# A change to a kernel

A Trainium2 kernel in Tile for eight cores. Each change is traced through the code before it is run; then its result is given, and at the end why.

## The inputs

From the reference program:

~~~python
kernel_name = 'mk_decoder_preln_d1_seqx_r4_75b89a'
~~~

The reference program's inputs, by name, type and shape, before any split over the cores:

~~~text
x: bfloat16 [4, 512, 512]
ctx_1024: bfloat16 [4, 512, 256]
L0_attn_Wq: bfloat16 [512, 2048]
L0_attn_Wk: bfloat16 [512, 128]
L0_attn_Wv: bfloat16 [512, 128]
L0_attn_Wo: bfloat16 [2048, 512]
L0_xattn_in_proj_w: bfloat16 [512, 256]
L0_xattn_conv_w: bfloat16 [512, 1, 4]
L0_xattn_conv_b: bfloat16 [512]
L0_xattn_x_proj_w: bfloat16 [48, 512]
L0_xattn_dt_proj_w: bfloat16 [512, 16]
L0_xattn_dt_proj_b: bfloat16 [512]
L0_xattn_A_log: bfloat16 [512, 16]
L0_xattn_D: bfloat16 [512]
L0_ffn_gate_w: bfloat16 [32, 512]
L0_ffn_gate_bias: bfloat16 [32]
L0_ffn_fc1_w: bfloat16 [256, 512]
L0_ffn_fc2_w: bfloat16 [512, 256]
L0_ffn_w1: bfloat16 [32, 256, 256]
L0_ffn_w2: bfloat16 [32, 256, 256]
L0_ffn_shared_up_w: bfloat16 [1024, 512]
L0_ffn_shared_down_w: bfloat16 [512, 1024]
~~~

## The kernel

This version passes the check below.

~~~python
from contextlib import ExitStack
import numpy as np
import ml_dtypes
import concourse.bass as bass
from concourse import mybir
from concourse.libnrt import get_dma_mask_from_physical, logical_to_physical_core_id
F32 = mybir.dt.float32
BF = mybir.dt.bfloat16
F16 = mybir.dt.float16
I32 = mybir.dt.int32
AF = mybir.ActivationFunctionType
ALU = mybir.AluOpType
PSUM = bass.MemoryType.PSUM
POOL = mybir.EngineType.Pool
PAIR = ("core_a", "core_b")
ALL = ("core_a", "core_b", "hbm")
SCALE = float(1.0 / np.sqrt(128.0))
def input_shard_spec():
    return {
        "x": (PAIR, None, None),
        "ctx_1024": (PAIR, None, None),
        "L0_ffn_w1": (ALL, None, None),
        "L0_ffn_w2": (ALL, None, None),
        "L0_ffn_shared_up_w": (ALL, None),
        "L0_ffn_shared_down_w": (None, ALL),
    }
def _route(arm, peer):
    src = arm.logical
    dst = src - src % 8 + peer
    ps = logical_to_physical_core_id(src)
    pd = logical_to_physical_core_id(dst)
    return pd % 8, arm.pa.rid, get_dma_mask_from_physical(ps, pd)
def _consts():
    eye = np.eye(128, dtype=np.float32)
    mk = np.zeros((2, 128, 2, 128), np.float32)
    mk[0, :, 0] = eye
    mk[1, :, 1] = eye
    ic = np.zeros((128, 160), np.float32)
    ic[:, 0:128] = eye
    for n in range(32):
        ic[16 + n, 128 + n] = 1
        ic[80 + n, 128 + n] = 1
    return mk, ic
def _sz(dt):
    return 4 if dt == F32 else 2
def kernel(tc, ins, outs):
    nc = tc.nc
    out = outs[0]
    x = ins["x"]
    ctx = ins["ctx_1024"]
    W = {k.split("_", 2)[2] if k.startswith("L0_") else k: v for k, v in ins.items()}
    bf = ml_dtypes.bfloat16
    mk_np, ic_np = _consts()
    hS = nc.sync.partition_id() % 2
    own = bass.ds(hS, 1)
    oth = bass.ds(1 - hS, 1)
    hV = nc.vector.partition_id() % 2
    ownV = bass.ds(hV, 1)
    with ExitStack() as st:
        P = st.enter_context(tc.tile_pool(name="P", bufs=1))
        PS = st.enter_context(tc.tile_pool(name="PS", bufs=1, space=PSUM))
        DR = st.enter_context(tc.tile_pool(name="DR", bufs=1, space=bass.MemoryType.DRAM))
        nm = [0]
        def T(shape, dt, name, off, bufs=1):
            return P.tile(shape, dt, name=name, tag=name, bufs=bufs, offset=off)
        class Region:
            def __init__(self, base, size):
                self.p, self.end = base, base + size
            def __call__(self, shape, dt, name, bufs=1):
                n = _sz(dt) * int(np.prod(shape[1:]))
                n = (n + 31) // 32 * 32
                off = self.p
                self.p += n * bufs
                assert self.p <= self.end, (name, self.p, self.end)
                if bufs > 1:
                    return lambda: T(shape, dt, name, off, bufs)
                return T(shape, dt, name, off)
        def ps(tag, bufs, shape=(128, 512), dt=F32):
            nm[0] += 1
            return PS.tile(list(shape), dt, name=f"{tag}{nm[0]}", tag=tag, bufs=bufs)
        K = 1024
        base = [0]
        def region(size):
            size = int(size)
            r = base[0]
            base[0] += size
            return r, size
        cst = region(106.75 * K)
        rW, rA, rE, rM, rD, rX = (region(k * K) for k in (16, 16, 27, 10, 24, 8))
        C = Region(*cst)
        every = C([128, 8, 5120], BF, "every")
        gpar = C([128, 2, 2, 128], F32, "gpar")
        xdr = C([112, 512], F32, "xdr")
        gath = nc.dram_tensor("gath", [2, 8, 128, 512], BF).ap()
        cc = st.enter_context(
            tc.collective(
                replica_groups=[list(range(8))],
                shared_outs=[every[:], gpar[:], xdr[:], gath],
                sems=6,
            )
        )
        s_w, s_x, s_g, s_o = cc.sems[0], cc.sems[1], cc.sems[2:4], cc.sems[4:6]
        def cnt(src, dst):
            return bin(get_dma_mask_from_physical(
                logical_to_physical_core_id(src), logical_to_physical_core_id(dst)
            )).count("1")
        def pair_send(dst, srcs, sem, lat):
            for arm in tc.SwitchCoreId([POOL], n=128):
                r = arm.logical % 8
                tp, rid, mask = _route(arm, r ^ 1)
                cc.remote_dma(
                    dst, srcs[r % 2], remote_sem=sem, pid=tp, routing_id=rid, dma_engine_mask=mask
                )
                cc.wait_inc(sem, cnt(arm.logical ^ 1, arm.logical), acquire=[dst], expected_ns=lat)
        A = Region(rD[0] + 4 * K, 28 * K)
        D = Region(*rD)
        xnT = D([128, 4, 512], F16, "xnT")
        inw = A([128, 2, 256], BF, "inw")
        ctx_sb = A([128, 4, 256], BF, "ctx_sb")
        idc = C([128, 160], BF, "idc")
        xs = C([128, 2, 2, 512], BF, "xs")
        cw = C([128, 2, 4], BF, "cw")
        cb = C([128, 2], BF, "cb")
        xpw = A([48, 2, 128], BF, "xpw")
        dtw = C([128, 2, 112], BF, "dtw")
        dtb = C([128, 2], BF, "dtb")
        dpar = C([128, 2], BF, "dpar")
        alog = C([128, 2, 16], BF, "alog")
        wk = A([128, 4, 128], BF, "wk")
        wv = A([128, 4, 128], BF, "wv")
        nc.vector.memset(dtw[:], 0.0)
        blocks = lambda k, pat: W[k].rearrange(pat, two=2, p=128)[own]
        nc.scalar.dma_start(out=ctx_sb[:], in_=ctx[0].rearrange("(b p) m -> p b m", p=128))
        nc.scalar.dma_start(out=idc[:], in_=nc.inline_tensor(ic_np.astype(bf), name="c_id")[:, :])
        nc.sync.dma_start(out=inw[:], in_=blocks("in_proj_w", "(j two p) d -> two p j d"))
        nc.sync.dma_start(out=cw[:], in_=blocks("conv_w", "(j two p) o t -> two p j (o t)"))
        xv = x[0].rearrange("(j two p) d -> p j two d", two=2, p=128)
        for j in range(2):
            nc.scalar.dma_start(out=xs[:, j], in_=xv[:, j])
        nc.sync.dma_start(out=xpw[:], in_=blocks("x_proj_w", "r (j two p) -> two r j p"))
        nc.sync.dma_start(out=alog[:], in_=blocks("A_log", "(j two p) n -> two p j n"))
        nc.sync.dma_start(out=cb[:], in_=blocks("conv_b", "(j two p) -> two p j"))
        nc.sync.dma_start(out=dtw[:, :, 0:16], in_=blocks("dt_proj_w", "(j two p) r -> two p j r"))
        nc.sync.dma_start(out=dtb[:], in_=blocks("dt_proj_b", "(j two p) -> two p j"))
        nc.sync.dma_start(out=dpar[:], in_=blocks("D", "(j two p) -> two p j"))
        nc.sync.dma_start(out=wk[:], in_=W["Wk"].rearrange("(k p) e -> p k e", p=128))
        nc.sync.dma_start(out=wv[:], in_=W["Wv"].rearrange("(k p) e -> p k e", p=128))
        w1n = T([128, 4, 2, 256], BF, "w1n", rA[0] + 8 * K)
        w2n = T([128, 4, 2, 256], BF, "w2n", rA[0] + 12 * K)
        upn = T([128, 4, 128], BF, "upn", rA[0] + 5 * K)
        dnn = T([128, 4, 128], BF, "dnn", rA[0] + 6 * K)
        xn = T([128, 4, 512], F16, "xn", rE[0] + 18 * K)
        gb = C([128, 32], BF, "gb")
        mk = C([128, 2, 128], F32, "mk")
        WQ = W["Wq"].rearrange("(k p) e -> p k e", p=128)
        def wload(name, slot, src):
            t = T([128, 4, 512], BF, name, slot)
            nc.sync.dma_start(out=t[:], in_=src)
            return t
        WO = W["Wo"].rearrange("(k p) e -> p k e", p=128)
        nc.sync.dma_start(out=w1n[:], in_=W["w1"].rearrange("e (a p) l -> p e a l", p=128))
        nc.sync.dma_start(out=w2n[:], in_=W["w2"].rearrange("e (a p) l -> p e a l", p=128))
        nc.sync.dma_start(out=upn[:], in_=W["shared_up_w"].rearrange("p (k d) -> p k d", k=4))
        nc.sync.dma_start(out=dnn[:], in_=W["shared_down_w"].rearrange("(k p) i -> p k i", p=128))
        fc1n = T([128, 2, 512], BF, "fc1n", rA[0])
        fc2n = T([128, 4, 256], BF, "fc2n", rA[0] + 2 * K)
        gwn = T([32, 512], BF, "gwn", rA[0] + 4 * K)
        nc.sync.dma_start(out=fc1n[:], in_=W["fc1_w"].rearrange("(a p) d -> p a d", p=128))
        nc.sync.dma_start(out=fc2n[:], in_=W["fc2_w"].rearrange("(a p) d -> p a d", p=128))
        nc.sync.dma_start(out=gwn[:], in_=W["gate_w"][:, :])
        wqs = [wload(f"wq{k}", rW[0] + 4 * K * k, WQ[:, :, 512 * k : 512 * (k + 1)]) for k in (0, 1)]
        nc.sync.dma_start(out=gb[:], in_=W["gate_bias"][:].unsqueeze(0).to_broadcast([128, 32]))
        nc.sync.dma_start(out=mk[:], in_=nc.inline_tensor(mk_np, name="c_mk")[own])
        fc1T = C([128, 4, 256], BF, "fc1T")
        fc2T = C([128, 2, 512], BF, "fc2T")
        gwT = C([128, 4, 32], BF, "gwT")
        xdp = T([112, 512], F32, "xdp", rW[0] + 8 * K)
        st.enter_context(tc.manual_schedule(engines={
            mybir.EngineType.PE, mybir.EngineType.Activation, mybir.EngineType.DVE, POOL,
            mybir.EngineType.SP,
        }))
        V = nc.vector
        warm = T([128, 512], BF, "warm", rE[0] + 25 * K)
        V.memset(warm[:], 0.0)
        idb = idc[:, 0:128]
        idh = C([128, 128], F16, "idh")
        idf = C([128, 128], F32, "idf")
        cbf = C([128, 2], F32, "cbf")
        cwf = C([128, 2, 4], F32, "cwf")
        mhalf = C([128, 1], F32, "mhalf")
        V.memset(mhalf[:], -0.5)
        ctxT = [A([128, 512], BF, f"ctxT{m}") for m in range(2)]
        inT = A([128, 2, 256], BF, "inT")
        u = C([128, 2, 512], F32, "u")
        xh = A([128, 2, 515], BF, "xh")
        xl = A([128, 2, 515], BF, "xl")
        uh = A([128, 2, 512], BF, "uh")
        ul = A([128, 2, 512], BF, "ul")
        xpT = A([128, 2, 112], BF, "xpT")
        xd32 = A([112, 512], F32, "xd32")
        diag = A([128, 8, 128], BF, "diag")
        va = C([128, 4, 129], F16, "va")
        nc.gpsimd.memset(xh[:, :, 0:3], 0.0)
        nc.gpsimd.memset(xl[:, :, 0:3], 0.0)
        nc.gpsimd.memset(xpT[:], 0.0)
        nc.gpsimd.memset(va[:, :, 128:129], 1.0)
        def pe_busy(n):
            t = ps("y", 1)
            for _ in range(n):
                nc.tensor.matmul(t[:], lhsT=warm[:, 0:128], rhs=warm[:], start=True, stop=True)
        pe_busy(8)
        for m in range(2):
            t = ps("m", 3, (128, 512), BF)
            for b in range(4):
                nc.tensor.transpose(
                    t[:, b * 128 : (b + 1) * 128], ctx_sb[:, b, m * 128 : (m + 1) * 128], idb
                )
            (V.tensor_copy if m else nc.scalar.copy)(ctxT[m][:], t[:])
        t = ps("m", 3, (128, 2, 256), BF)
        for m in range(2):
            for b in range(2):
                nc.tensor.transpose(
                    t[:, m, b * 128 : (b + 1) * 128], inw[:, b, m * 128 : (m + 1) * 128], idb
                )
        V.tensor_copy(inT[:], t[:])
        pe_busy(4)
        xin = []
        for e in range(2):
            p = ps("bc", 2)
            xin.append(p)
            for k in range(2):
                nc.tensor.matmul(
                    p[:], lhsT=inT[:, k, e * 128 : (e + 1) * 128], rhs=ctxT[k][:],
                    start=(k == 0), stop=(k == 1),
                )
        pe_busy(2)
        V.tensor_copy(cwf[:], cw[:])
        nc.scalar.copy(xh[:, 0, 3:515], xin[0][:])
        nc.scalar.copy(xh[:, 1, 3:515], xin[1][:])
        for k in range(4):
            V.tensor_scalar(diag[:, k, :], idb, cwf[:, 0, k : k + 1], None, ALU.mult)
        nc.gpsimd.tensor_tensor(
            diag[:, 4:8], idb.unsqueeze(1).to_broadcast([128, 4, 128]),
            cwf[:, 1].unsqueeze(2).to_broadcast([128, 4, 128]), ALU.mult,
        )
        nc.gpsimd.tensor_copy(idf[:], idb)
        for e in range(2):
            V.tensor_tensor(xl[:, e, 3:515], xin[e][:], xh[:, e, 3:515], ALU.subtract)
        aexp = C([128, 2, 16], F32, "aexp")
        nc.scalar.activation(aexp[:], alog[:], AF.Exp)
        V.tensor_copy(cbf[:], cb[:])
        tx = ps("m", 3, (128, 2, 64), BF)
        for e in range(2):
            nc.tensor.transpose(tx[:, e, 0:48], xpw[:, e, :], idb[0:48, 0:48])
        qs = [ps("S", 2), ps("S", 2)]
        for e in range(2):
            i = 0
            for s in (xh, xl):
                for k in range(4):
                    nc.tensor.matmul(
                        qs[e][:], lhsT=diag[:, e * 4 + k, :], rhs=s[:, e, k : k + 512],
                        start=(i == 0), stop=(i == 7),
                    )
                    i += 1
            nc.scalar.activation(u[:, e, :], qs[e][:], AF.Silu, bias=cbf[:, e : e + 1])
        V.tensor_copy(xpT[:, :, 0:48], tx[:, :, 0:48])
        V.tensor_copy(xpT[:, :, 64:112], tx[:, :, 0:48])
        V.tensor_copy(idh[:], idb)
        f_s6 = C([128, 6], F32, "s6", 4)
        f_mv = C([128, 2], F32, "mv", 4)
        f_rs = C([128, 1], F32, "rs", 4)
        def ln_stats(src):
            s6, mv, rs = f_s6(), f_mv(), f_rs()
            V.bn_stats(s6[:], src)
            V.bn_aggr(mv[:], s6[:])
            V.tensor_scalar(mv[:, 1:2], mv[:, 1:2], 1e-5, None, ALU.add)
            nc.gpsimd.tensor_tensor(rs[:], mv[:, 1:2], mhalf[:], ALU.pow)
            return mv, rs
        LX = [(f_s6(), f_mv(), f_rs()) for _ in range(4)]
        for b in range(2):
            V.bn_stats(LX[b][0][:], xs[:, 0, b, :])
        dtT = C([112, 2, 128], BF, "dtT")
        for e in range(2):
            V.tensor_copy(uh[:, e, :], u[:, e, :])
            V.tensor_tensor(ul[:, e, :], u[:, e, :], uh[:, e, :], ALU.subtract)
            if e == 0:
                V.bn_stats(LX[2][0][:], xs[:, 1, 0, :])
        p = ps("m", 3)
        for e in range(2):
            for k, s in enumerate((uh, ul)):
                nc.tensor.matmul(
                    p[0:112, :], lhsT=xpT[:, e, :], rhs=s[:, e, :],
                    start=(e == 0 and k == 0), stop=(e == 1 and k == 1),
                )
        nc.scalar.copy(xdp[:], p[0:112, :])
        for arm in tc.SwitchCoreId([POOL], n=128):
            r = arm.logical % 8
            tp, rid, mask = _route(arm, r ^ 1)
            cc.remote_dma(xdr[:], xdp[:], remote_sem=s_x, pid=tp, routing_id=rid, dma_engine_mask=mask)
        V.bn_stats(LX[3][0][:], xs[:, 1, 1, :])
        V.tensor_copy(dtw[:, :, 64:80], dtw[:, :, 0:16])
        for s6, mv, rs in LX:
            V.bn_aggr(mv[:], s6[:])
        for s6, mv, rs in LX:
            V.tensor_scalar(mv[:, 1:2], mv[:, 1:2], 1e-5, None, ALU.add)
            nc.gpsimd.tensor_tensor(rs[:], mv[:, 1:2], mhalf[:], ALU.pow)
        mine = T([128, 5120], BF, "mine", rM[0])
        def ex_t(e):
            t = ps("m", 3, (128, 1024), BF)
            if e < 4:
                for kl in range(2):
                    for a in range(2):
                        for h, w in ((0, w1n), (512, w2n)):
                            nc.tensor.transpose(
                                t[:, h + kl * 256 + a * 128 : h + kl * 256 + (a + 1) * 128],
                                w[:, e, a, kl * 128 : (kl + 1) * 128], idb,
                            )
            else:
                for k in range(4):
                    nc.tensor.transpose(t[:, k * 128 : (k + 1) * 128], upn[:, k, :], idb)
                    nc.tensor.transpose(t[:, 512 + k * 128 : 512 + (k + 1) * 128], dnn[:, k, :], idb)
            return lambda eng: eng(mine[:, e * 1024 : (e + 1) * 1024], t[:])
        for e in range(4):
            ex_t(e)(V.tensor_copy if e == 2 else nc.scalar.copy)
        t = ps("m", 3, (128, 2, 128), BF)
        for j in range(2):
            nc.tensor.transpose(t[0:112, j, :], dtw[:, j, :], idb)
        pe_busy(4)
        for arm in tc.SwitchCoreId([POOL], n=128):
            cc.wait_inc(s_x, cnt(arm.logical ^ 1, arm.logical), acquire=[xdr[:]], expected_ns=5000)
        for b in range(4):
            _, mv, rs = LX[b]
            V.tensor_scalar(
                xn[:, b, :], xs[:, b // 2, b % 2, :], mv[:, 0:1], rs[:], ALU.subtract, ALU.mult
            )
        V.tensor_copy(dtT[:], t[0:112, :, :])
        aneg = C([128, 2, 16], F32, "aneg")
        V.tensor_scalar(aneg[:], aexp[:], -1.0, None, ALU.mult)
        dtbf = C([128, 2], F32, "dtbf")
        V.tensor_copy(dtbf[:], dtb[:])
        dpf = C([128, 2], F32, "dpf")
        V.tensor_copy(dpf[:], dpar[:])
        for b in range(4):
            t = ps("m", 3, (128, 4, 128), F16)
            for k in range(4):
                nc.tensor.transpose(t[:, k, :], xn[:, b, k * 128 : (k + 1) * 128], idh[:])
            (V.tensor_copy if b % 2 else nc.scalar.copy)(xnT[:, :, b * 128 : (b + 1) * 128], t[:])
        kT = C([128, 512], F16, "kT")
        pk = ps("m", 3)
        for k in range(4):
            nc.tensor.matmul(pk[:], lhsT=wk[:, k, :], rhs=xnT[:, k, :], start=(k == 0), stop=(k == 3))
        xd = C([112, 512], BF, "xd")
        dt = T([128, 2, 512], F32, "dt", rX[0])
        dtu = T([128, 2, 512], F32, "dtu", rX[0] + 4 * K)
        E2 = Region(*rE)
        f_da = E2([128, 2, 256], F32, "da", 4)
        f_ss = E2([128, 2, 256], F32, "ss", 7)
        f_bs = E2([128, 1, 256], F32, "bs", 3)
        f_yt = lambda: T([128, 2, 256], F32, "yt", rE[0] + 8 * K + 14 * K + 3 * K)
        carry = C([128, 16, 2], F32, "carry")
        DD = [None]
        def d_diag():
            DD[0] = T([128, 2, 128], F32, "dd", rW[0] + 8 * K)
            for j in range(2):
                nc.gpsimd.tensor_scalar(DD[0][:, j, :], idf[:], dpf[:, j : j + 1], None, ALU.mult)
        U = [dict() for _ in range(32)]
        y = [None, None]
        def lsl(i):
            c = i // 16
            return slice(c * 256, (c + 1) * 256)
        def sc_bc(i, later=False):
            u_ = [(0, i), (1, i - 2)]
            u_ = [(k, m) for k, m in u_ if 0 <= m < 32]
            bc = ps("bc", 2, (128, 2, 256))
            for k, m in u_:
                col = 128 + 16 * k + m % 16
                nc.tensor.matmul(
                    bc[:, k, :], lhsT=idc[0:112, col : col + 1].to_broadcast([112, 128]),
                    rhs=xd[:, lsl(m)], start=True, stop=True,
                )
            if i < 32:
                bs = U[i]["bs"] = f_bs()
                if later:
                    return lambda: nc.scalar.copy(bs[:, 0, :], bc[:, 0, :])
                nc.scalar.copy(bs[:, 0, :], bc[:, 0, :])
            if i >= 2:
                U[i - 2]["c"] = bc
        def sc_da(i):
            da = f_da()
            U[i]["da"] = da
            for j in range(2):
                nc.scalar.activation(
                    da[:, j, :], dt[:, j, lsl(i)], AF.Exp, scale=aneg[:, j, i % 16 : i % 16 + 1]
                )
        def sc_db(i):
            ss = f_ss()
            U[i]["s"] = ss
            nc.gpsimd.tensor_tensor(
                ss[:], dtu[:, :, lsl(i)], U[i]["bs"][:].to_broadcast([128, 2, 256]), ALU.mult
            )
        def fc_t(which):
            if which == 0:
                t = ps("m", 3, (128, 4, 256), BF)
                for k in range(4):
                    for a in range(2):
                        nc.tensor.transpose(
                            t[:, k, a * 128 : (a + 1) * 128], fc1n[:, a, k * 128 : (k + 1) * 128], idb
                        )
                nc.vector.tensor_copy(fc1T[:], t[:])
            elif which == 1:
                t = ps("m", 3, (128, 2, 512), BF)
                for k in range(2):
                    for a in range(4):
                        nc.tensor.transpose(
                            t[:, k, a * 128 : (a + 1) * 128], fc2n[:, a, k * 128 : (k + 1) * 128], idb
                        )
                nc.vector.tensor_copy(fc2T[:], t[:])
            else:
                t = ps("m", 3, (128, 4, 32), BF)
                for k in range(4):
                    nc.tensor.transpose(t[:, k, :], gwn[:, k * 128 : (k + 1) * 128], idb[0:32, 0:32])
                nc.scalar.copy(gwT[:], t[:])
        f_pT = D([128, 4, 512], F16, "pT", 2)
        f_qT = D([128, 2, 256], F16, "qT", 2)
        f_o16 = D([128, 2, 2, 128], F16, "o16", 2)
        rcs = C([128, 32], F32, "rcs")
        rbad = C([128, 32], BF, "rbad")
        rbig = C([128, 32], BF, "rbig")
        nbf = C([1, 1], F32, "nbf")
        nbad = C([1, 1], I32, "nbad")
        mx = C([128, 1], F32, "mx")
        oTt = D([128, 16, 256], F16, "oT")
        H = [dict() for _ in range(8)]
        def at_q(hp, a, evac=nc.scalar.copy):
            d = H[hp]
            wq = wqs[hp // 2]
            if a == 0:
                d["qp"] = ps("m", 3)
            p = d["qp"]
            for k in range(4):
                c = (hp % 2) * 256 + a * 128
                nc.tensor.matmul(
                    p[:, a * 256 : (a + 1) * 256], lhsT=wq[:, k, c : c + 128],
                    rhs=xqT[:, k, :, :], start=(k == 0), stop=(k == 3),
                )
            if a == 1:
                d["q"] = f_qT()
                evac(d["q"][:], p[:].rearrange("p (a q) -> p a q", a=2))
        def at_s(hp, t4):
            d = H[hp]
            if t4 == 0:
                d["p"] = f_pT()
            s = ps("S", 2)
            nc.tensor.matmul(
                s[:], lhsT=kT[:, t4 * 128 : (t4 + 1) * 128], rhs=d["q"][:], start=True, stop=True
            )
            nc.scalar.activation(d["p"][:, t4, :], s[:], AF.Exp, scale=SCALE)
        def at_av(hp):
            d = H[hp]
            d["av"] = []
            for qb in range(2):
                av = ps("m", 3, (128, 2, 129))
                for a in range(2):
                    for t4 in range(4):
                        c = a * 256 + qb * 128
                        nc.tensor.matmul(
                            av[:, a, :], lhsT=d["p"][:, t4, c : c + 128], rhs=va[:, t4, :],
                            start=(t4 == 0), stop=(t4 == 3),
                        )
                d["av"].append(av)
        def at_norm(hp):
            d = H[hp]
            d["o"] = f_o16()
            for qb in range(2):
                rc = rcs[:, 4 * hp + 2 * qb : 4 * hp + 2 * qb + 2].unsqueeze(2)
                av = d["av"][qb]
                nc.vector.reciprocal(rc, av[:, :, 128:129])
                nc.vector.tensor_tensor(
                    d["o"][:, qb, :, :], av[:, :, 0:128], rc.to_broadcast([128, 2, 128]), ALU.mult
                )
        def at_t(hp):
            d = H[hp]
            t = ps("m", 3, (128, 4, 128), F16)
            for a in range(2):
                for qb in range(2):
                    nc.tensor.transpose(t[:, a * 2 + qb, :], d["o"][:, qb, a, :], idh[:])
            nc.vector.tensor_copy(
                oTt[:, 2 * hp : 2 * hp + 2, :].rearrange("p a q -> p (a q)"),
                t[:].rearrange("p a q -> p (a q)"),
            )
        def sc_scan(i, j):
            ss, da = U[i]["s"], U[i]["da"]
            nc.vector.tensor_tensor_scan(
                ss[:, j, :], da[:, j, :], ss[:, j, :],
                0.0 if i < 16 else carry[:, i % 16, j : j + 1], ALU.mult, ALU.add,
            )
        def sc_carry(i):
            if i < 16:
                nc.gpsimd.tensor_copy(carry[:, i, :], U[i]["s"][:, :, 255])
        def sc_mul(i):
            ss = U[i]["s"]
            nc.vector.tensor_tensor(
                ss[:], ss[:], U[i]["c"][:, 1:2, :].to_broadcast([128, 2, 256]), ALU.mult
            )
        def sc_add(i):
            if i < 30 and i % (4 if i < 20 else 2):
                nc.gpsimd.tensor_tensor(U[i]["s"][:], U[i - 1]["s"][:], U[i]["s"][:], ALU.add)
        def sc_sum(i):
            w = 4 if i < 20 else 2 if i < 30 else 1
            if i % w == w - 1:
                c, n = i // 16, i % 16
                first = n == 3
                if first:
                    y[c] = ps("y", 1, (128, 2, 256))
                nc.tensor.matmul(
                    y[c][:], lhsT=idf[:], rhs=U[i]["s"][:], start=first, stop=(n == 15),
                    skip_group_check=True,
                )
        def sc_du(c, *js):
            for j in js:
                nc.tensor.matmul(
                    y[c][:, j, :], lhsT=DD[0][:, j, :], rhs=u[:, j, c * 256 : (c + 1) * 256], start=False,
                    stop=False, skip_group_check=True,
                )
        def step(i, extras, small=()):
            def few(k):
                for op in small[k] if small else ():
                    op()
            if i + 2 < 34:
                sc_bc(i + 2)
            if i + 2 < 32:
                sc_da(i + 2)
            if 0 <= i - 1 < 32:
                sc_carry(i - 1)
            if i + 1 < 32:
                sc_db(i + 1)
            if i < 32:
                sc_scan(i, 0)
            few(0)
            if i < 32:
                sc_scan(i, 1)
            few(1)
            if 0 <= i - 2 < 32:
                sc_add(i - 2)
            if 0 <= i - 1 < 32:
                sc_mul(i - 1)
            few(2)
            if i >= 31:
                if i - 3 < 30:
                    sc_sum(i - 3)
                sc_sum(i - 1)
            for f in extras:
                f()
            if 0 <= i - 3 < 28:
                sc_sum(i - 3)
        V.tensor_tensor(xd32[:], xdp[:], xdr[:], ALU.add)
        V.tensor_copy(xd[:], xd32[:])
        V.tensor_tensor(xd[64:112, :], xd32[64:112, :], xd[64:112, :], ALU.subtract)
        pdt = []
        for j in range(2):
            p = ps("m", 3)
            pdt.append(p)
            nc.tensor.matmul(p[:], lhsT=dtT[:, j, :], rhs=xd[:], start=True, stop=True)
        bs0 = sc_bc(0, True)
        xqT = C([128, 4, 2, 128], F16, "xqT")
        for j in range(2):
            V.tensor_copy(
                xqT[:, :, j : j + 1, :],
                xnT[:].rearrange("p k (j two q) -> p k j two q", j=2, two=2)[:, :, j, ownV, :],
            )
        V.tensor_copy(kT[:], pk[:])
        nc.scalar.activation(dt[:, 0, :], pdt[0][:], AF.Softplus, bias=dtbf[:, 0:1])
        V.tensor_tensor(dtu[:, 0, :], dt[:, 0, :], u[:, 0, :], ALU.mult)
        bs0()
        nc.scalar.activation(dt[:, 1, :], pdt[1][:], AF.Softplus, bias=dtbf[:, 1:2])
        V.tensor_tensor(dtu[:, 1, :], dt[:, 1, :], u[:, 1, :], ALU.mult)
        at_q(0, 0)
        at_q(0, 1, V.tensor_copy)
        sc_da(0)
        sc_bc(1)
        sc_db(0)
        sc_da(1)
        p = ps("m", 3)
        for b in range(4):
            for k in range(4):
                nc.tensor.matmul(
                    p[:, b * 128 : (b + 1) * 128], lhsT=xnT[:, k, b * 128 : (b + 1) * 128],
                    rhs=wv[:, k, :], start=(k == 0), stop=(k == 3),
                )
        V.tensor_copy(va[:, :, 0:128], p[:].rearrange("p (b e) -> p b e", b=4))
        for k in (2, 3):
            wqs.append(wload(f"wq{k}", rW[0] + 4 * K * k, WQ[:, :, 512 * k : 512 * (k + 1)]))
        wos = [None] * 4
        def wo_load(k):
            wos[k] = wload(f"wo{k}", (rW if k < 2 else rA)[0] + 4 * K * k, WO[:, 4 * k : 4 * k + 4, :])
        A2 = Region(*rA)
        x1 = A2([128, 2, 512], F32, "x1")
        z = A2([128, 2, 512], F32, "z")
        x2 = A2([128, 2, 512], F32, "x2")
        f_nb = C([128, 1], F32, "nb", 2)
        OP = [None, None]
        def oproj(qb, lo, hi):
            if lo == 0:
                OP[qb] = ps("m", 3)
            for k in range(lo, hi):
                nc.tensor.matmul(
                    OP[qb][:], lhsT=oTt[:, k, qb * 128 : (qb + 1) * 128], rhs=wos[k // 4][:, k % 4, :],
                    start=(k == 0), stop=(k == 15),
                )
        LS = [None, None]
        def x1_a(qb):
            nc.vector.tensor_tensor(
                x1[:, qb : qb + 1, :], OP[qb][:].unsqueeze(1), xs[:, qb, ownV, :], ALU.add
            )
        def at_flag():
            nc.vector.tensor_scalar(rbig[:], rcs[:], 1.0, None, ALU.is_gt)
            nc.vector.scalar_tensor_tensor(rbad[:], rcs[:], 2.0**-25, rbig[:], ALU.is_lt, ALU.max)
            p = ps("m", 3, (128, 32))
            nc.tensor.matmul(p[0:1, :], lhsT=va[:, 0, 128:129], rhs=rbad[:], start=True, stop=True)
            nc.vector.tensor_reduce(nbf[:], p[0:1, :], mybir.AxisListType.X, ALU.add)
            nc.vector.tensor_copy(nbad[:], nbf[:])
        def at_safe():
            for hp in range(8):
                d = H[hp]
                wq = T([128, 4, 256], BF, f"wqr{hp}", rD[0])
                nc.scalar.dma_start(out=wq[:], in_=WQ[:, :, 256 * hp : 256 * (hp + 1)])
                qp = ps("m", 3)
                for a in range(2):
                    for k in range(4):
                        nc.tensor.matmul(
                            qp[:, a * 256 : (a + 1) * 256], lhsT=wq[:, k, a * 128 : (a + 1) * 128],
                            rhs=xqT[:, k, :, :], start=(k == 0), stop=(k == 3),
                        )
                d["q"] = f_qT()
                nc.scalar.copy(d["q"][:], qp[:].rearrange("p (a q) -> p a q", a=2))
                d["p"] = f_pT()
                for a in range(2):
                    for qb in range(2):
                        s = ps("S", 2)
                        nc.tensor.matmul(
                            s[:], lhsT=d["q"][:, a, qb * 128 : (qb + 1) * 128], rhs=kT[:],
                            start=True, stop=True,
                        )
                        nc.vector.tensor_reduce(mx[:], s[:], mybir.AxisListType.X, ALU.max)
                        nc.vector.tensor_scalar(mx[:], mx[:], -SCALE, None, ALU.mult)
                        pe = T([128, 512], F16, f"pe{hp}{a}{qb}", rD[0] + 2 * K)
                        nc.scalar.activation(pe[:], s[:], AF.Exp, bias=mx[:], scale=SCALE)
                        t = ps("m", 3, (128, 4, 128), F16)
                        for t4 in range(4):
                            nc.tensor.transpose(t[:, t4, :], pe[:, t4 * 128 : (t4 + 1) * 128], idh[:])
                        c = a * 256 + qb * 128
                        nc.vector.tensor_copy(d["p"][:, :, c : c + 128], t[:])
                at_av(hp)
                at_norm(hp)
                at_t(hp)
            for qb in range(2):
                oproj(qb, 0, 16)
                x1_a(qb)
        def at_check():
            bad = nc.values_load(
                nbad[0:1, 0:1], engines=[mybir.EngineType.PE, mybir.EngineType.Activation, mybir.EngineType.DVE, mybir.EngineType.SP],
                min_val=0, max_val=4096,
            )
            with tc.If(bad > 0):
                at_safe()
        def x1_s(qb):
            LS[qb] = ln_stats(x1[:, qb, :])
        def x1_b(qb):
            mv, rs = LS[qb]
            nb = f_nb()
            nc.vector.tensor_scalar(nb[:], mv[:, 0:1], rs[:], -1.0, ALU.mult, ALU.mult)
            nc.scalar.activation(z[:, qb, :], x1[:, qb, :], AF.Silu, bias=nb[:], scale=rs[:])
        f_g = A2([128, 2, 2, 128], F32, "g", 2)
        YT = [None, None]
        def fin_b(c):
            L = slice(c * 256, (c + 1) * 256)
            G[c] = g = f_g()
            for j in range(2):
                nc.vector.tensor_tensor(
                    g[:, :, j, :], y[c][:, j, :].rearrange("p (r l) -> p r l", r=2),
                    z[:, j, L].rearrange("p (r l) -> p r l", r=2), ALU.mult,
                )
            pair_send(gpar[:, c], (g[:, 1], g[:, 0]), s_g[c], 4000)
        D2 = Region(*rD)
        f_nf = D2([128, 512], F32, "nf", 1)
        f_nh = D2([128, 512], BF, "nh", 1)
        f_nl = D2([128, 512], BF, "nl", 1)
        f_nxT = D2([128, 4, 128], BF, "nxT", 2)
        f_nlT = D2([128, 4, 128], BF, "nlT", 2)
        f_hs = D2([128, 8, 128], BF, "hs", 2)
        rls = [rW[0] + (9 + k) * K for k in range(7)] + [rW[0] + k * K for k in range(8)]
        f_rl = lambda k: T([128, 2, 2, 128], BF, f"rl{k % 15}", rls[k % 15])
        f_rw = D2([128, 2, 2, 128], BF, "rw", 2)
        f_xl = D2([128, 2, 128], BF, "xlT", 2)
        f_yl = D2([128, 2, 128], BF, "ylT", 2)
        f_ob = D2([128, 512], BF, "ob", 2)
        f_cwT = D2([32, 128], BF, "cwT", 2)
        GS = {k: C([128, n], F32, "g_" + k) for k, n in
              (("ex", 32), ("sc", 32), ("sb", 32), ("m8", 32), ("gs", 8), ("g8", 8), ("pen", 4),
               ("t8", 8), ("ws", 32), ("sum", 1))}
        f_cwb = C([128, 32], BF, "cwb", 2)
        N = [dict(), dict()]
        def h_x2p(j, g, part):
            if part == 0:
                N[j]["xp"] = ps("bc", 2) if j else ps("m", 3)
            p = N[j]["xp"]
            for c in range(4):
                jj, hh = c // 2, c % 2
                pc = p[:, c * 128 : (c + 1) * 128]
                if part == 0:
                    nc.tensor.matmul(
                        pc, lhsT=g[:, hh, jj, :], rhs=mk[:, hh, :], start=(c == 0), stop=False,
                        skip_group_check=True,
                    )
                else:
                    nc.tensor.matmul(
                        pc, lhsT=gpar[:, j, jj, :], rhs=mk[:, 1 - hh, :], start=False, stop=True,
                        skip_group_check=True,
                    )
        def h_x2v(j):
            nc.vector.tensor_tensor(x2[:, j, :], x1[:, j, :], N[j]["xp"][:], ALU.add)
            N[j]["ln"] = ln_stats(x2[:, j, :])
        def h_nf(j):
            mv, rs = N[j]["ln"]
            nf, nh = f_nf, f_nh
            if j:
                nc.vector.tensor_scalar(nh[:], x2[:, j, :], mv[:, 0:1], rs[:], ALU.subtract, ALU.mult)
            nc.vector.tensor_scalar(nf[:], x2[:, j, :], mv[:, 0:1], rs[:], ALU.subtract, ALU.mult)
            if not j:
                nc.scalar.copy(nh[:], nf[:])
        def h_nl(j):
            nc.vector.tensor_tensor(f_nl[:], f_nf[:], f_nh[:], ALU.subtract)
        def h_t(j, which):
            s = (f_nh, f_nl)[which]
            d = (f_nxT, f_nlT)[which]()
            N[j]["nx" if which == 0 else "nl"] = d
            t = ps("m", 3, (128, 4, 128), BF)
            for k in range(4):
                nc.tensor.transpose(t[:, k, :], s[:, k * 128 : (k + 1) * 128], idb)
            (nc.vector.tensor_copy if j else nc.scalar.copy)(d[:], t[:])
        def h_gate(j):
            lg = ps("m", 3, (128, 32))
            i = 0
            for s in (N[j]["nx"], N[j]["nl"]):
                for k in range(4):
                    nc.tensor.matmul(
                        lg[:], lhsT=s[:, k, :], rhs=gwT[:, k, :], start=(i == 0), stop=(i == 7)
                    )
                    i += 1
            ex = N[j]["ex"] = GS["ex"]
            nc.scalar.activation(ex[:], lg[:], AF.Exp, scale=-1.0)
        def h_route(j):
            ex = GS["ex"]
            sc, sb, m8, gs, g8, pen, t8, wsl_, sm = (GS[k] for k in
                ("sc", "sb", "m8", "gs", "g8", "pen", "t8", "ws", "sum"))
            cwb = N[j]["cwb"] = f_cwb()
            m83 = m8[:].rearrange("p (a b) -> p a b", a=4)
            sb3 = sb[:].rearrange("p (a b) -> p a b", a=4)
            V = nc.vector
            ops = [
                lambda: V.tensor_scalar(ex[:], ex[:], 1.0, None, ALU.add),
                lambda: V.reciprocal(sc[:], ex[:]),
                lambda: V.tensor_tensor(sb[:], sc[:], gb[:], ALU.add),
            ] + [
                lambda q=q: V.max(out=m8[:, 8 * q : 8 * q + 8], in_=sb[:, 8 * q : 8 * q + 8]) for q in range(4)
            ] + [
                lambda: V.memset(gs[:, 4:8], -1e30),
                lambda: V.tensor_tensor(gs[:, 0:4], m83[:, :, 0], m83[:, :, 1], ALU.add),
                lambda: V.max(out=g8[:], in_=gs[:]),
                lambda: V.tensor_scalar(pen[:], gs[:, 0:4], g8[:, 1:2], -1e30, ALU.is_lt, ALU.mult),
                lambda: V.tensor_tensor(sb3, sb3, pen[:].unsqueeze(2).to_broadcast([128, 4, 8]), ALU.add),
                lambda: V.max(out=t8[:], in_=sb[:]),
                lambda: V.scalar_tensor_tensor(wsl_[:], sb[:], t8[:, 7:8], sc[:], ALU.is_ge, ALU.mult),
                lambda: V.tensor_reduce(sm[:], wsl_[:], mybir.AxisListType.X, ALU.add),
                lambda: V.reciprocal(sm[:], sm[:]),
                lambda: V.tensor_scalar(cwb[:], wsl_[:], sm[:], 2.5, ALU.mult, ALU.mult),
            ]
            return ops
        def h_cw(j):
            cwb = N[j]["cwb"]
            t = ps("m", 3, (128, 128), BF)
            nc.tensor.transpose(t[0:32, :], cwb[:], idb)
            cwT = N[j]["cwT"] = f_cwT()
            nc.vector.tensor_copy(cwT[:], t[0:32, :])
            cw = N[j]["cw"] = T([128, 32, 1, 128], BF, f"cwbc{j}", rE[0] if j else rM[0])
            cwd = DR.tile([32, 128], BF, name=f"cwd{j}", tag=f"cwd{j}")
            nc.sync.dma_start(out=cwd[:], in_=cwT[:])
            for q in range(4):
                E = slice(8 * q, 8 * q + 8)
                nc.sync.dma_start(
                    out=cw[:, E, 0, :], in_=cwd[E, :].unsqueeze(0).to_broadcast([128, 8, 128])
                )
        def l_lat(j):
            xlT = N[j]["xl"] = f_xl()
            nxT = N[j]["nx"]
            p = ps("m", 3, (128, 2, 128))
            for a in range(2):
                for k in range(4):
                    nc.tensor.matmul(
                        p[:, a, :], lhsT=fc1T[:, k, a * 128 : (a + 1) * 128], rhs=nxT[:, k, :],
                        start=(k == 0), stop=(k == 3),
                    )
            nc.scalar.copy(xlT[:], p[:])
        def l_up(j, i):
            nxT = N[j]["nx"]
            if i == 0:
                N[j]["hs"] = f_hs()
            p = ps("S", 2, (128, 4, 128))
            for a in range(4):
                for k in range(4):
                    nc.tensor.matmul(
                        p[:, a, :], lhsT=every[:, i + a, 4096 + k * 128 : 4096 + (k + 1) * 128],
                        rhs=nxT[:, k, :], start=(k == 0), stop=(k == 3),
                    )
            nc.scalar.activation(N[j]["hs"][:, i : i + 4, :], p[:], AF.Relu)
        def l_sq(j, i):
            r3 = N[j]["hs"][:, i : i + 4, :]
            nc.vector.tensor_tensor(r3, r3, r3, ALU.mult)
        def l_down(j, lo=0, hi=8):
            if lo == 0:
                N[j]["acc"] = ps("m", 3)
            acc = N[j]["acc"]
            for i in range(lo, hi):
                nc.tensor.matmul(
                    acc[:], lhsT=N[j]["hs"][:, i, :], rhs=every[:, i, 4608:5120], start=(i == 0), stop=False
                )
        def e_up(j, ep, sq):
            p = ps("S", 2, (128, 2, 2, 128))
            w = every[:, ep // 2]
            xlT = N[j]["xl"]
            for e2 in range(2):
                o = ((2 * ep + e2) % 4) * 1024
                for a in range(2):
                    for k in range(2):
                        nc.tensor.matmul(
                            p[:, e2, a, :], lhsT=w[:, o + k * 256 + a * 128 : o + k * 256 + (a + 1) * 128],
                            rhs=xlT[:, k, :], start=(k == 0), stop=(k == 1),
                        )
            rl = N[j][ep] = f_rl(16 * j + ep)
            N[j]["sq", ep] = sq
            nc.scalar.activation(rl[:], p[:], AF.Relu)
            if sq:
                nc.scalar.activation(rl[:], rl[:], AF.Square)
        def e_mul(j, ep):
            rl = N[j][ep]
            sq = N[j]["sq", ep]
            c = N[j]["cw"][:, 2 * ep : 2 * ep + 2].to_broadcast([128, 2, 2, 128])
            if sq is None and ep % 2:
                nc.scalar.activation(rl[:], rl[:], AF.Square)
                sq = 1
            if sq is None:
                rw = f_rw()
                nc.vector.tensor_tensor(rw[:], rl[:], c, ALU.mult)
                nc.vector.tensor_tensor(rl[:], rw[:], rl[:], ALU.mult)
            else:
                nc.vector.tensor_tensor(rl[:], rl[:], c, ALU.mult)
        def e_down(j, ep):
            w = every[:, ep // 2]
            hT = N[j][ep]
            if ep == 0:
                N[j]["yl"] = ps("m", 3, (128, 2, 128))
            yl = N[j]["yl"]
            for e2 in range(2):
                o = ((2 * ep + e2) % 4) * 1024 + 512
                for b in range(2):
                    for a in range(2):
                        nc.tensor.matmul(
                            yl[:, b, :], lhsT=w[:, o + a * 256 + b * 128 : o + a * 256 + (b + 1) * 128],
                            rhs=hT[:, e2, a, :], start=(ep == 0 and e2 == 0 and a == 0 and b == 0),
                            stop=(ep == 15 and e2 == 1 and a == 1), skip_group_check=True,
                        )
        ov = out.rearrange("b (j two p) d -> j b two p d", two=2, p=128)
        def tail_a(j):
            N[j]["ylT"] = f_yl()
            nc.scalar.copy(N[j]["ylT"][:], N[j]["yl"][:])
        def tail(j):
            acc, ylT, ob = N[j]["acc"], N[j]["ylT"], f_ob()
            for b in range(2):
                nc.tensor.matmul(
                    acc[:], lhsT=ylT[:, b, :], rhs=fc2T[:, b, :], start=False, stop=(b == 1)
                )
            nc.vector.tensor_tensor(ob[:], acc[:], x2[:, j, :], ALU.add)
            for arm in tc.SwitchCoreId([POOL, mybir.EngineType.SP], n=128):
                r = arm.logical % 8
                if r == 0:
                    cc.wait_inc(s_o[j], sum(cnt(arm.logical + q, arm.logical) for q in range(1, 8)), acquire=[gath])
                    nc.sync.dma_start(out=ov[j, 0, 0], in_=ob[:])
                    nc.sync.dma_start(
                        out=ov[j, 1:4], in_=gath[j, 2:8].rearrange("(b two) p d -> b two p d", two=2)
                    )
                    nc.sync.dma_start(out=ov[j, 0, 1], in_=gath[j, 1])
                else:
                    tp, rid, mask = _route(arm, 0)
                    cc.remote_dma(
                        gath[j, r], ob[:], remote_sem=s_o[j], pid=tp, routing_id=rid, dma_engine_mask=mask
                    )
        inc = []
        def gather_weights():
            inc.append(cc.remote_dma_broadcast_einops(
                every[:], mine[:], remote_sem=s_w, repeat="R p f -> S p R f"
            ))
        G = [None, None]
        X = {i: [] for i in range(40)}
        FN = {i: [[], [], []] for i in range(40)}
        def fine(i, k, f, *a):
            FN[i][k].append(lambda: f(*a))
        def add(i, f, *a):
            X[i].append(lambda: f(*a))
        for i in range(14):
            hp = 1 + i // 2
            if i % 2 == 0:
                if i:
                    add(i, at_s, hp, 0)
                if hp >= 2:
                    add(i, at_t, hp - 2)
                if hp < 7:
                    if hp == 1:
                        add(i, at_q, hp + 1, 0)
                    add(i, at_q, hp + 1, 1)
                if not i:
                    add(i, at_s, 0, 2)
                    add(i, at_s, 0, 3)
                    add(i, at_s, hp, 0)
                add(i, at_s, hp, 1)
            else:
                add(i, at_av, hp - 1)
                add(i, at_s, hp, 2)
                if hp < 6:
                    add(i, at_q, hp + 2, 0)
                add(i, at_s, hp, 3)
                add(i, at_norm, hp - 1)
        b = 14
        add(b, at_t, 6)
        add(b, at_av, 7)
        add(b, at_norm, 7)
        add(b + 1, oproj, 0, 0, 8)
        add(b + 1, at_t, 7)
        add(b + 1, at_flag)
        add(b + 2, oproj, 0, 8, 16)
        add(b + 3, oproj, 1, 0, 8)
        fine(b + 3, 1, x1_a, 0)
        add(b + 4, oproj, 1, 8, 16)
        fine(b + 5, 1, x1_a, 1)
        fine(b + 5, 2, at_check)
        add(b + 5, x1_s, 0)
        add(b + 5, x1_s, 1)
        add(b - 5, d_diag)
        add(b - 3, sc_du, 0, 0)
        add(b - 2, sc_du, 0, 1)
        add(b + 6, x1_b, 0)
        add(b + 6, x1_b, 1)
        add(3, fc_t, 1)
        add(5, fc_t, 2)
        add(3, gather_weights)
        add(2, wo_load, 0)
        for k in (1, 2, 3):
            add(5, wo_load, k)
        F = b + 7
        add(F, fin_b, 0)
        add(F + 1, lambda: h_x2p(0, G[0], 0))
        add(F + 2, lambda: h_x2p(0, G[0], 1))
        fine(F + 3, 2, h_x2v, 0)
        add(F + 3, sc_du, 1, 0, 1)
        fine(F + 4, 1, h_nf, 0)
        fine(F + 4, 2, h_nl, 0)
        add(F + 4, h_t, 0, 0)
        add(F + 4, h_t, 0, 1)
        add(F + 5, lambda: cc.wait_inc(s_w, inc[0], acquire=[every[:]]))
        add(F + 5, h_gate, 0)
        add(F + 5, l_lat, 0)
        for k, op in enumerate(h_route(0)):
            fine(F + 6 + k // 9, k % 9 // 3, op)
        add(F + 5, l_up, 0, 0)
        add(F + 6, l_up, 0, 4)
        fine(F + 6, 2, l_sq, 0, 0)
        fine(F + 8, 2, l_sq, 0, 4)
        fine(F + 8, 0, h_cw, 0)
        add(F + 9, l_down, 0, 0, 4)
        ne, nd = [0, 0], [0, 0]
        def eu(j, n=1):
            for _ in range(n):
                if ne[j] < 16:
                    e_up(j, ne[j], 1 if j else None)
                    ne[j] += 1
        def M(j, n=1):
            for _ in range(n):
                k = nd[j]
                if k < 16:
                    e_mul(j, k)
                if 2 <= k < 18:
                    e_down(j, k - 2)
                eu(j)
                nd[j] += 1
        for i, n in ((6, 1), (7, 2), (8, 2), (9, 2)):
            add(F + i, eu, 0, n)
        at_s(0, 0)
        at_s(0, 1)
        at_q(1, 0)
        at_q(1, 1)
        EX = ex_t(4)
        fc_t(0)
        EX(V.tensor_copy)
        for i in range(33):
            step(i, X[i], FN[i])
        fin_b(1)
        def R(lo, hi):
            for op in RT[lo:hi]:
                op()
        RT = h_route(1)
        eu(0, 2)
        l_down(0, 4, 8)
        M(0, 1)
        h_x2p(1, G[1], 0)
        M(0, 3)
        h_x2p(1, G[1], 1)
        h_x2v(1)
        M(0, 4)
        h_nf(1)
        h_nl(1)
        h_t(1, 0)
        M(0)
        h_t(1, 1)
        M(0, 2)
        h_gate(1)
        l_lat(1)
        l_up(1, 0)
        R(0, 9)
        M(0, 2)
        l_up(1, 4)
        R(9, 14)
        M(0, 2)
        R(14, 18)
        M(0, 18 - nd[0])
        tail_a(0)
        eu(1, 2)
        h_cw(1)
        eu(1, 1)
        tail(0)
        l_sq(1, 0)
        l_sq(1, 4)
        eu(1, 4)
        l_down(1)
        eu(1, 6)
        M(1, 18)
        tail_a(1)
        tail(1)
~~~

## The check

Each version is built for the chip and then run in the instruction-level simulator with its race detector on. The run must end, and the outputs must be finite and agree with the reference within bounds. A version can fail by a data race, a semaphore race, a deadlock, NaN or inf, wrong values, a read of memory that it has not written, or a refusal by the build. The simulator fills memory that was never written with NaN and refuses most reads of bytes that still belong to an earlier tile. Tile gives a tile its slot at its first write; tiles of one tag take their slots in the order in which the code first writes them, while other ready work may be reordered; a deadlock over slots is found when the kernel is built.

## Change 1, to the kernel above

~~~diff
--- before.py
+++ after.py
@@ -780,6 +780,9 @@
             cwb = N[j]["cwb"]
             t = ps("m", 3, (128, 128), BF)
             nc.tensor.transpose(t[0:32, :], cwb[:], idb)
+            N[j]["cwp"] = t
+        def h_cwd(j):
+            t = N[j]["cwp"]
             cwT = N[j]["cwT"] = f_cwT()
             nc.vector.tensor_copy(cwT[:], t[0:32, :])
             cw = N[j]["cw"] = T([128, 32, 1, 128], BF, f"cwbc{j}", rE[0] if j else rM[0])
@@ -838,6 +841,9 @@
                         )
             rl = N[j][ep] = f_rl(16 * j + ep)
             N[j]["sq", ep] = sq
+            if sq == 2:
+                nc.vector.scalar_tensor_tensor(rl[:], p[:], 0.0, p[:], ALU.max, ALU.mult)
+                return
             nc.scalar.activation(rl[:], p[:], AF.Relu)
             if sq:
                 nc.scalar.activation(rl[:], rl[:], AF.Square)
@@ -974,25 +980,26 @@
         add(F + 6, l_up, 0, 4)
         fine(F + 6, 2, l_sq, 0, 0)
         fine(F + 8, 2, l_sq, 0, 4)
-        fine(F + 8, 0, h_cw, 0)
+        fine(F + 8, 0, h_cwd, 0)
         add(F + 9, l_down, 0, 0, 4)
         ne, nd = [0, 0], [0, 0]
         def eu(j, n=1):
             for _ in range(n):
                 if ne[j] < 16:
-                    e_up(j, ne[j], 1 if j else None)
+                    e_up(j, ne[j], 1 + ne[j] % 2 if j else None)
                     ne[j] += 1
         def M(j, n=1):
             for _ in range(n):
                 k = nd[j]
                 if k < 16:
                     e_mul(j, k)
-                if 2 <= k < 18:
-                    e_down(j, k - 2)
+                if 4 <= k < 20:
+                    e_down(j, k - 4)
                 eu(j)
                 nd[j] += 1
         for i, n in ((6, 1), (7, 2), (8, 2), (9, 2)):
             add(F + i, eu, 0, n)
+        add(F + 7, h_cw, 0)
         at_s(0, 0)
         at_s(0, 1)
         at_q(1, 0)
@@ -1007,20 +1014,21 @@
             for op in RT[lo:hi]:
                 op()
         RT = h_route(1)
+        l_down(0, 4, 8)
         eu(0, 2)
-        l_down(0, 4, 8)
-        M(0, 1)
+        M(0, 2)
         h_x2p(1, G[1], 0)
-        M(0, 3)
+        M(0, 4)
         h_x2p(1, G[1], 1)
         h_x2v(1)
-        M(0, 4)
+        M(0, 1)
         h_nf(1)
         h_nl(1)
+        M(0, 4)
         h_t(1, 0)
         M(0)
         h_t(1, 1)
-        M(0, 2)
+        M(0)
         h_gate(1)
         l_lat(1)
         l_up(1, 0)
@@ -1030,17 +1038,18 @@
         R(9, 14)
         M(0, 2)
         R(14, 18)
-        M(0, 18 - nd[0])
+        M(0, 20 - nd[0])
         tail_a(0)
+        eu(1)
+        h_cw(1)
+        h_cwd(1)
         eu(1, 2)
-        h_cw(1)
-        eu(1, 1)
         tail(0)
         l_sq(1, 0)
         l_sq(1, 4)
         eu(1, 4)
         l_down(1)
         eu(1, 6)
-        M(1, 18)
+        M(1, 20)
         tail_a(1)
         tail(1)
~~~

### Trace

1. The diff, in order.
 - `h_cw` is split: the transpose of `cwb` into an "m" PSUM tile stays in `h_cw`, and that tile is stored as `N[j]["cwp"]`. The new `h_cwd` copies it to `cwT` and makes the `cwd` and `cw` DMAs.
 - `e_up` gains a branch `sq == 2`: one VectorE `scalar_tensor_tensor` from the "S" tile `p` to `rl`, then a return.
 - `fine(F + 8, 0, h_cw, 0)` becomes `h_cwd`. `add(F + 7, h_cw, 0)` is new.
 - `eu` passes `1 + ne[j] % 2` for j=1.
 - `e_down` lags `e_mul` by 4 instead of 2.
 - The tail is reordered, and the `M` totals go from 18 to 20.

2. `cwp` for j=0. `F = 21`. `h_route(0)` has 3+4+10 = 17 operations, and it sets `N[0]["cwb"]` when the list is built. Operation k=16 writes `cwb`, at `F + 6 + 1` = 28 with index `16 % 9 // 3` = 2, so it is in `few(2)` of step 28. The extras of step 28 come later: `eu(0, 2)`, then `h_cw(0)`. `few(0)` of step 29 runs `h_cwd(0)`, so the key exists and the bytes are written. The next "m" first write is `acc` in step 30, after the `cwT` copy. This closes.

3. `cwp` for j=1. `R(14, 18)` finishes `cwb`, then come `M(0, 3)`, `tail_a(0)`, `eu(1)`, `h_cw(1)` and `h_cwd(1)`. The "m" tag has three slots: `acc(0)`, `yl(0)` (freed by the copy in `tail_a`) and `cwp`. No fourth tile is live. `cwbc1` at `rE[0]` spans 32*128*2 = 8192 bytes, over the old `da` slots, whose last scan is long past in program order. This closes.

4. Trip counts for j=0. The steps place 1+2+2+2 = 7 `e_up`, and `eu(0, 2)` makes 9. The `M` trips before the final call are 2+4+1+4+1+1+2+2 = 17, and `20 - nd[0]` = 3. Trips 0 to 15 run `e_mul`, and trips 4 to 19 run `e_down` 0 to 15. All sixteen pairs go through, and `tail_a(0)` follows the last. For j=1, `M(1, 20)` does the same.

5. Does the lag of 4 overrun the 15 `rl` tags for j=0? `e_up(0,15)` uses `f_rl(15)`, slot 0, held by pair 0. Nine pairs are up before trip 0, so trip k raises pair 9+k and pair 15 comes in trip 6. `e_down(0,0)` is in trip 4, earlier in the code. For j=1, pair m takes slot (m+1)%15; the holders in pass 0 are all read before `eu(1)`. This closes.

6. The same for pair 15 of j=1: `f_rl(31)` is slot 1, held by `f_rl(16)`, pair 0 of j=1. Ups before `M(1, 20)`: 1+2+4+6 = 13. Trips 0, 1 and 2 raise pairs 13, 14 and 15. `e_down(1,0)` is now in trip 4, after the write that needs its slot; in the old code it stood in trip 2 just before `eu`. Is this a cycle?
 - The write of `rl` for pair 15 is on VectorE (`1 + 15 % 2` = 2). It waits for the release of pair 0, that is, for the TensorE reads in `e_down(1,0)`.
 - On TensorE, the matmuls of pair 15 precede those reads, but they need only an "S" slot. Pair 13 held it, and its reader is an earlier VectorE write into slot 14, free since pass 0.
 - `e_down(1,0)` needs `rl` of pair 0 after `e_mul(1,0)`, which stands in trip 0 on VectorE, ahead of the waiting write. Its `yl` takes an "m" slot; `yl(0)`, `cwp` and, after `tail(0)`, `acc(0)` are free.
 TensorE can therefore run ahead to trip 4 while VectorE waits. There is a stall between the engines but no closed loop: nothing before `e_down(1,0)` on TensorE depends on the held VectorE write.

7. The reordered `l_down(0, 4, 8)` now stands before `eu(0, 2)`. It reads `hs` 4 to 7, written by `l_up(0, 4)` in step 27 and squared in step 29. `acc` was opened in step 30. No change of values follows.

8. `h_x2p(1, G[1], 0)` stands after `fin_b(1)`, and part 1 after two further groups of `M`. It stays in its "bc" tile, read by `h_x2v(1)`; no other "bc" tile is written after step 31. `h_nf` and `h_nl` fill `f_nh` and `f_nl`, and `h_t(1, 0)` and `h_t(1, 1)` read them later; `bufs=1` and no further writer. This closes.

9. The new operation: `nc.vector.scalar_tensor_tensor(rl[:], p[:], 0.0, p[:], ALU.max, ALU.mult)`. Algebraically max(p,0)*p is relu(p) squared, so the formula is right. The operands: `p = ps("S", 2, (128, 2, 2, 128))` is a PSUM tile, fp32, 512 columns, one bank. The first tensor input is `p[:]`, and the second tensor input is `p[:]` again; 0.0 is an immediate. Is that legal? The Trainium skill's PSUM page says a VectorE instruction may take at most one tensor input from PSUM; given two, trn2 reads the second as zeros without an error. Pointer scalars are exempt, but `p[:]` here is a full tensor stream, not a [P,1] scalar, and the exempt instruction pairs named there do not include this one.

10. Is there a mixed operand elsewhere that would make this ordinary? `sc_mul` takes `ss` in SBUF with `c` in PSUM; `fin_b` takes `y` in PSUM with `z` in SBUF; `tail` takes `acc` with `x2`; `h_x2v` takes `x1` with `xp`; `at_norm` takes `av` with `rc` from `rcs` in SBUF. Each has a single PSUM tensor. The new line is the only one with two.

11. Is the branch reached? `eu(1, ...)` passes 1 for even pairs and 2 for odd pairs, so pairs 1, 3, ..., 15 of j=1 use it on every core. If the operand were accepted and acted as the chip does, max(p,0)*0 = 0 and half the routed experts of the second half would drop out of `yl(1)`, giving finite wrong outputs. If it is checked, the kernel is refused.

12. Weighing. The split of `h_cw`, the counts, the slots and the PSUM tags hold, and the late `e_down(1,0)` is a wait that TensorE can satisfy. What remains is the instruction with both tensor inputs in PSUM, reached on every schedule. It breaks an operand rule of the engine, so a refusal while the kernel is built is the likeliest first event. Wrong values from a second input read as zeros come next, and a pass remains possible if neither the build nor the simulator enforces the rule.

Verdict before the run: the build refuses it (chance of passing: 24 in 100).

### Result

The version was refused by the build.

~~~text
AssertionError: scalar_tensor_tensor: in0 and in1 cannot both be in PSUM; an instruction reads at most one non-scalar input from PSUM (copy one to SBUF first)
~~~

## Trying a fix

Step 9 found it: `in0` and `in1` of the message's `scalar_tensor_tensor` are both `p[:]`, an "S" tile in PSUM. A repair can square an SBUF operand, still on VectorE; `rl` can hold the clipped values first. Step 10's other printed lines need no change.

~~~diff
--- before.py
+++ after.py
@@ -843,5 +843,6 @@
             N[j]["sq", ep] = sq
             if sq == 2:
-                nc.vector.scalar_tensor_tensor(rl[:], p[:], 0.0, p[:], ALU.max, ALU.mult)
+                nc.vector.tensor_scalar(rl[:], p[:], 0.0, None, ALU.max)
+                nc.vector.tensor_tensor(rl[:], rl[:], rl[:], ALU.mult)
                 return
             nc.scalar.activation(rl[:], p[:], AF.Relu)
~~~

The first operation has one tensor input, in PSUM, and the second reads only `rl` in SBUF, as `l_sq` does with `r3`. Rounding to BF before the square matches the even pairs. No tile is added. The remaining risk is what the refusal hid: pair 15 of j=1 waits for `e_down(1, 0)` in trip 4, but TensorE can reach it and `e_mul(1, 0)` stands earlier on VectorE. That wait should close, so a pass is likely. Chance of passing: 85 in 100.

The patched version passed the check.

The run confirms that one PSUM input per instruction satisfies the build and that the rest of change 1 passes with it; the patched version was not run on a chip. The patch removes the fault itself: `e_up` no longer has an instruction with two tensor inputs in PSUM. The odd pairs of j=1 stay on VectorE, but the single fused instruction becomes two, with a rounding to BF between them. The lag, the `h_cw` split and the reordered tail stay as changed.

## Why change 1 failed

A VectorE instruction may read at most one non-scalar input from PSUM. The build's assertion enforces this, and the Trainium skill's PSUM page states the same limit. The 0.0 is a scalar and does not count.

The message names no line of the kernel; the first instruction of this form is that of pair 1 of j=1, in the `eu(1, 2)` after `h_cwd(1)`. Before the change, ScalarE alone read `p`, as its single tensor input, and the `Square` read `rl` in SBUF.

On a chip. The build refuses this version, so no program exists and nothing reaches a chip.

The trace in hindsight. Step 9 decided it, and step 11 correctly shows that the odd pairs of j=1 reach the line.

Step 8 is right that no other "bc" tile is written after step 31: `step` calls `sc_bc(i + 2)` only while `i + 2 < 34`, so the last such tile is written as step 31 begins, and the only later "bc" tile is the one that `h_x2p(1, G[1], 0)` takes, which the step sets apart as its own. Its "two further groups of `M`" before part 1 holds only if counted from `fin_b(1)`: between part 0 and part 1 stands the single call `M(0, 4)`. The closing of the step stands.

Step 6 names three "m" slots as free for `yl(1)`, but `l_down(1)` has by then taken one of them for `acc(1)`, which lives until `tail(1)`. Two remain, so its conclusion stands.

Step 12 left open whether the build enforces the rule; the message settles that it does. The lag of 4 and the `h_cw` split stay in the patched version. Its pass agrees with step 6, since pair 15 of j=1 is still written on VectorE and still waits for `e_down(1, 0)` in trip 4.

To carry over. When a change gives a VectorE instruction two tensor inputs, check where each one lives: at most one may be in PSUM, and the same PSUM tile passed twice, as in a squaring fused with an evacuation, counts as two.
